# A change to a kernel

A Trainium2 kernel in raw Bass. Each change is traced through the code before it is run; then its result is given, and at the end why.

## The inputs

The reference program's inputs, by name, type and shape:

~~~text
x: float32 [16, 64, 256]
ctx_512: float32 [16, 64, 64]
L0_xattn_Wq: float32 [2048, 256]
L0_xattn_w_kc_q: float32 [16, 128, 192]
L0_xattn_w_kc_kv: float32 [16, 128, 64]
L0_xattn_W_qr: float32 [16, 192, 64]
L0_xattn_W_kr: float32 [16, 64, 64]
L0_xattn_Wo: float32 [256, 2048]
L0_ffn_router_w: float32 [16, 256]
L0_ffn_expert_bias: float32 [16]
L0_ffn_gate_proj: float32 [16, 256, 224]
L0_ffn_up_proj: float32 [16, 256, 224]
L0_ffn_down_proj: float32 [16, 224, 256]
~~~

## The kernel

This version passes the check below. Parts that the changes do not touch are left out, as marked.

~~~python
import math
from contextlib import ExitStack
import numpy as np
import concourse.bass as bass
from concourse import mybir
F32 = mybir.dt.float32
F16 = mybir.dt.float16
I32 = mybir.dt.int32
U32 = mybir.dt.uint32
ALU = mybir.AluOpType
ACT = mybir.ActivationFunctionType
AX = mybir.AxisListType
P = 128
B, S, D = 16, 64, 256
L, DC = 64, 64
H, K, CQ, R = 16, 128, 192, 64
E, F, TOPK = 16, 224, 4
T = B * S // P
IC = D // P
FH = F // 2
NP = H // 2
EPS = 1e-5
HALVES = (slice(0, 64), slice(64, 128))
XR = D + E + 1
CAP = B * S + P
ROWS = E * CAP
PH = 8
SEEN = 5
NT = (B * S * TOPK + PH * P - E) // P + E
UN = 8
BEHIND = 2
XB = 3
SURE = B * S * TOPK // P // UN
CH = 4
NG = -(-(NT + 1) // UN)
NOWHERE = 8192
C_IDN, C_ROPE_C, C_ROPE_S, C_HALF, C_IOTA, C_STEP, C_UPTO, C_G, C_GP, C_FLOOR, C_BASE, C_TRC, C_TRI, C_END = (
    int(v) for v in np.cumsum([0, P, DC, DC, 2, E, E * T, E * E, 1, 1, E, E, E, P]))
def build(nc, x, ctxd, const, wqrp, wkrb, kcqT_a, kcqp_b, wq, kckv, woT, rwT, bias, wgu, wd, out):
    with ExitStack() as es:
        def sb(name, shape, dt=F32):
            return es.enter_context(nc.sbuf_tensor(name, shape, dt))
        def sem(name):
            return es.enter_context(nc.semaphore(name))
        X = sb("X", [P, T, D])
        XNF = sb("XNF", [P, UN * XR])
        XN = XNF[:, 0:T * D].rearrange("p (t i) -> p t i", t=T)
        XNT = sb("XNT", [P, IC, T * P])
        KVD = sb("KVD", [P, B, DC])
        CN = sb("CN", [P, C_END])
        IDN = CN[:, C_IDN:C_IDN + P]
        RC = CN[:, C_ROPE_C:C_ROPE_C + DC]
        RS = CN[:, C_ROPE_S:C_ROPE_S + DC]
        HALF = CN[:, C_HALF:C_HALF + 2]
        IOTA = CN[:, C_IOTA:C_IOTA + E]
        STEP = CN[:, C_STEP:C_STEP + E * T].rearrange("p (e t) -> p e t", e=E)
        UPTO = CN[:, C_UPTO:C_UPTO + E * E].rearrange("p (e f) -> p e f", e=E)
        GCOL = CN[:, C_G:C_G + 1]
        GROW = CN[:, C_GP:C_GP + 1]
        FLOOR = CN[:, C_FLOOR:C_FLOOR + E]
        BASE = CN[:, C_BASE:C_BASE + E]
        TRC = CN[:, C_TRC:C_TRC + E]
        KR = sb("KR", [P, B, DC])
        KVT = sb("KVT", [P, B, L])
        QREG = sb("QREG", [P, H * CQ])
        WQR = QREG[:, NP * CQ:].rearrange("p (q c) -> p q c", q=NP)
        WKR = sb("WKR", [P, NP, P])
        WORK = sb("WORK", [P, 2 * H * K])
        KCA = WORK[:, 0:H * K].rearrange("p (h k) -> p h k", h=H)
        KCB = WORK[:, H * K:H * K + NP * K].rearrange("p (q k) -> p q k", q=NP)
        KT1 = WORK[:, H * K + NP * K:].rearrange("p (b d) -> p b d", d=DC)
        STAGE = sb("STAGE", [P, 2 * H * D])
        WQ = STAGE[:, 0:H * D].rearrange("p (h i) -> p h i", h=H)
        WO = STAGE[:, H * D:].rearrange("p (h i) -> p h i", h=H)
        WD = STAGE[0:FH, :].rearrange("p (e c i) -> p e c i", e=E, c=2)
        KCKV = sb("KCKV", [P, H, DC])
        CA = sb("CA", [P, H, DC])
        CB = sb("CB", [P, NP, 2, DC])
        EK = sb("EK", [P, H, DC])
        M = sb("M", [P, IC, H, DC])
        N = sb("N", [P, NP, D])
        GQ = QREG[:, 0:NP * P].rearrange("p (q n) -> p q n", q=NP)
        PR = WORK[:, 0:1024].rearrange("p (b q l) -> p b q l", b=2, q=NP)
        PT = WORK[:, 1024:2048].rearrange("p (b n) -> p b n", b=2)
        CT = WORK[:, 2048:3072].rearrange("p (q n) -> p q n", q=NP)
        NM = sb("NM", [P, 2, NP])
        SM = sb("SM", [P, 2, NP])
        RI = sb("RI", [P, 2, NP])
        ST6 = sb("ST6", [P, T, 6])
        MV = sb("MV", [P, T, 2])
        VE = sb("VE", [P, T])
        RSTD = sb("RSTD", [P, T])
# ... lines 93 to 96 left out
        MH = sb("MH", [P, 1])
        XE = sb("XE", [P, XB, XR])
        PADR = sb("PADR", [P, XR])
        XN2C = sb("XN2C", [P, IC, P])
        RW = sb("RW", [P, IC, E])
        BI = sb("BI", [P, E])
        LG = sb("LG", [P, E])
# ... lines 104 to 109 left out
        NAT = sb("NAT", [P, TOPK])
        S4 = sb("S4", [P, 1])
        R4 = sb("R4", [P, 1])
        OH = sb("OH", [P, TOPK, E])
        OW = sb("OW", [P, TOPK, E])
        OR = sb("OR", [P, TOPK, E])
        MT = sb("MT", [P, E], F16)
        TRI = sb("TRI", [P, P], F16)
        ONES = sb("ONES", [P, P], F16)
        RUN = sb("RUN", [P, E])
        RK = sb("RK", [P, E])
        PLACE = sb("PLACE", [P, XB, TOPK], I32)
        CMP = sb("CMP", [P, E, T])
        TE = sb("TE", [P, E])
        TR = sb("TR", [P, E])
        CUM = sb("CUM", [P, E, E])
        CS = sb("CS", [P, E])
        CI = sb("CI", [P, E])
        FL = sb("FL", [P, 3, E])
        EG = sb("EG", [P, 3])
        QE = sb("QE", [P, E])
        DQ = sb("DQ", [P, E])
        EXPG = sb("EXPG", [P, 1])
        NEXT = sb("NEXT", [P, 1])
        FROM = sb("FROM", [P, 1])
        BACK = sb("BACK", [P, P])
        MASK = sb("MASK", [P, P])
        DUMMY = sb("DUMMY", [P, 1])
        TAB = sb("TAB", [1, P], I32)
        TABR = sb("TABR", [1, P], I32)
        IDX = sb("IDX", [P, UN], U32)
        XG = XNF[:, :].rearrange("p (u i) -> p u i", u=UN)
        XGT = XNT[:, 0, 0:2 * IC * P].rearrange("p (t c n) -> p t c n", t=2, c=IC)
        YW = WORK[:, 0:UN * D].rearrange("p (u i) -> p u i", u=UN)
        WC = sb("WC", [P, UN])
        ZERO = sb("ZERO", [P, D])
        SUMA = M[:, :, :, :].rearrange("p c h d -> p (c h d)").rearrange("p (c i) -> p c i", c=CH)
        SUMB = N[:, :, :].rearrange("p q i -> p (q i)").rearrange("p (c i) -> p c i", c=CH)
        WGU = sb("WGU", [P, E, IC, 2 * F])
        SG = WORK[:, 3072:3072 + 2 * F].rearrange("p (b f) -> p b f", b=2)
        AC = WORK[:, 3584:3584 + 2 * F].rearrange("p (b f) -> p b f", b=2)
        ACT_T = CA[0:FH, :, :].rearrange("p h d -> p (h d)")[:, 0:4 * P].rearrange("p (b c n) -> p b c n", b=2, c=2)
        bank = [es.enter_context(nc.psum_tensor(f"bank{i}", [P, 512], F32)) for i in range(8)]
        ld = {n: sem(f"ld_{n}") for n in ("x0", "x1", "kv", "const", "qr0", "qr1", "kc0", "kc1", "wq0", "wq1", "wq2", "wq3",
                                          "kckv", "wo0", "wo1", "router", "wgu", "wd")}
        setup = sem("setup")
        ln_stats, ln_aggr, ln_eps, ln_rstd, ln_done = (sem(n) for n in ("ln_stats", "ln_aggr", "ln_eps", "ln_rstd", "ln_done"))
        ropa, ropc = sem("rope_products"), sem("rope_done")
        xt_done, xt_evac = sem("xt_done"), sem("xt_evac")
        kvt_done, kvt_evac = sem("kvt_done"), sem("kvt_evac")
        cb_zero, c_done, c_evac = sem("cb_zero"), sem("c_done"), sem("c_evac")
        ek_done, ek_evac = sem("ek_done"), sem("ek_evac")
        m_done, m_evac = sem("m_done"), sem("m_evac")
        n_done, n_evac = sem("n_done"), sem("n_evac")
# ... lines 164 to 167 left out
        ctx_done, ctx_evac = sem("ctx_done"), sem("ctx_evac")
# ... lines 169 to 178 left out
        casts, mt_done, rk_done, rk = sem("casts"), sem("mt_done"), sem("rk_done"), sem("rank_step")
# ... lines 180 to 187 left out
        rows = nc.dram_tensor("rows", (ROWS + P, XR), F32, kind="Internal").ap()
        odd = nc.dram_tensor("odd", (B * S, D), F32, kind="Internal").ap()
# ... lines 190 to 193 left out
        def no_tile(t):
            return isinstance(t, int) and not 0 <= t < T
# ... lines 196 to 202 left out
        def experts(engine, g, n, least=0, most=E - 1):
# ... lines 204 to 209 left out
        def positive(n):
            return not isinstance(n, int) or n > 0
# ... lines 212 to 215 left out
        def _(sp):
            def part(dst, src, g, n):
                h = slice(n * g, n * g + n)
                return sp.dma_start(dst[:, h, :], src[:, h, :])
            for g in range(2):
                part(WQR, wqrp, g, 4).then_inc(ld[f"qr{g}"], 16)
            for g in range(2):
                part(KCA, kcqT_a, g, 8).then_inc(ld[f"kc{g}"], 16)
                part(KCB, kcqp_b, g, 4).then_inc(ld[f"kc{g}"], 16)
            for g in range(4):
                part(WQ, wq, g, 4).then_inc(ld[f"wq{g}"], 16)
            sp.dma_start(KCKV[:, :, :], kckv).then_inc(ld["kckv"], 16)
            for g in range(2):
                part(WO, woT, g, 8).then_inc(ld[f"wo{g}"], 16)
            sp.dma_start(RW[:, :, :], rwT).then_inc(ld["router"], 16)
            sp.dma_start(BI[:, :], bias).then_inc(ld["router"], 16)
            sp.wait_ge(setup, 5)
            sp.dma_start(rows[0:ROWS, :].rearrange("(e c) i -> c e i", c=CAP)[0:P, :, :],
                         PADR[:, :].unsqueeze(1).to_broadcast([P, E, XR])).then_inc(padded, 16)
            sp.dma_start(rows[ROWS:ROWS + P, :], PADR[:, :]).then_inc(padded, 16)
            sp.dma_start(WGU[:, :, :, :], wgu).then_inc(ld["wgu"], 16)
            sp.wait_ge(m_done, 4)
            sp.wait_ge(n_done, 4)
            sp.dma_start(WD, wd).then_inc(ld["wd"], 16)
            sp.wait_ge(setup, 2)
            sp.dma_start(odd.rearrange("(t p) i -> p t i", p=P), ZERO[:, :].unsqueeze(1).to_broadcast([P, T, D])).then_inc(zeroed, 16)
            def store(t):
                sp.wait_ge(x1_done, t + 1)
# ... lines 244 to 289 left out
        def _(gp):
            gp.memset(ZERO[:, :], 0.0).then_inc(setup, 1)
            gp.memset(MH[:, :], -0.5).then_inc(setup, 1)
            gp.memset(CB[:, :, :, :], 0.0).then_inc(cb_zero, 1)
            gp.memset(NAT[:, :], math.e).then_inc(setup, 1)
            gp.memset(PADR[:, 0:D + E], 0.0).then_inc(setup, 1)
            gp.memset(PADR[:, D + E:XR], float(NOWHERE)).then_inc(setup, 1)
            gp.wait_ge(setup, 2)
            for u in range(2):
                gp.wait_ge(ln_eps, u + 1)
                h = slice(T // 2 * u, T // 2 * (u + 1))
                gp.tensor_tensor(RSTD[:, h], VE[:, h], MH[:, :].to_broadcast([P, T // 2]), ALU.pow).then_inc(ln_rstd, 1)
            gp.wait_ge(ld["kv"], 16)
            gp.wait_ge(ld["const"], 16)
            hd = DC // 2
            for lo in (0, hd):
                src = hd - lo
                gp.tensor_tensor(KT1[:, :, lo:lo + hd], KVD[:, :, src:src + hd],
                                 RS[:, lo:lo + hd].unsqueeze(1).to_broadcast([P, B, hd]), ALU.mult).then_inc(ropa, 1)
            gp.wait_ge(ropc, 1)
            def rstd2(t):
                if no_tile(t):
                    return
                gp.wait_ge(l2_eps, t + 1)
                gp.tensor_tensor(RSTD2[:, :], VE2[:, :], MH[:, :], ALU.pow).then_inc(l2_rstd, 1)
            def top(t):
                if no_tile(t):
# ... lines 317 to 319 left out
                if positive(t):
                    gp.wait_ge(xtra, 4 * t)
                gp.tensor_tensor(X4[:, :], NAT[:, :], D4[:, :], ALU.pow).then_inc(top_exp, 1)
            def place(t, ks=range(TOPK)):
                if no_tile(t):
# ... lines 325 to 372 left out
        def _(act):
            def evac(dst, src):
                return act.activation(dst, src, ACT.Copy)
            def part(dst, src, g, n):
                h = slice(n * g, n * g + n)
                return act.dma_start(dst[:, h, :], src[:, h, :])
            for g in range(2):
                part(WKR, wkrb, g, 4).then_inc(ld[f"qr{g}"], 16)
            for g in range(2):
                part(X, x, g, 4).then_inc(ld[f"x{g}"], 16)
            act.dma_start(CN[:, :], const).then_inc(ld["const"], 16)
            act.dma_start(KVD[:, :, :], ctxd).then_inc(ld["kv"], 16)
            def rotated(g):
                act.wait_ge(c_done, g + 1)
                evac(CA[:, 4 * g:4 * g + 4, :], bank[g][:, 0:256].rearrange("p (h d) -> p h d", h=4)).then_inc(c_evac, 1)
                act.wait_ge(cb_zero, 1)
                for u, lo in enumerate(HALVES):
                    evac(CB[lo, 2 * g:2 * g + 2, u, :],
                         bank[g][lo, 2 * P:2 * P + 2 * DC].rearrange("p (q d) -> p q d", q=2)).then_inc(c_evac, 1)
            def compressed(g):
                act.wait_ge(ek_done, g + 1)
                evac(EK[:, 4 * g:4 * g + 4, :],
                     bank[4 + g][:, 0:256].rearrange("p (h d) -> p h d", h=4)).then_inc(ek_evac, 1)
            def absorbed(g):
                act.wait_ge(m_done, g + 1)
                evac(M[:, :, 4 * g:4 * g + 4, :],
                     bank[g][:, :].rearrange("p (c h d) -> p c h d", c=IC, h=4)).then_inc(m_evac, 1)
            def inputs(g):
                act.wait_ge(xt_done, g + 1)
                evac(XNT[:, :, 2 * g * P:(2 * g + 2) * P],
                     bank[4 + g][:, :].rearrange("p (c n) -> p c n", c=IC)).then_inc(xt_evac, 1)
            for g in range(4):
                rotated(g)
            for g in range(4):
                compressed(g)
            for g in range(4):
                absorbed(g)
                inputs(g)
            act.wait_ge(setup, 2)
            def queries(t, g):
                if no_tile(t):
                    return
                act.wait_ge(g_done, 2 * t + g + 1)
                if positive(t):
                    act.wait_ge(s_done, 2 * t)
                evac(GQ[:, 4 * g:4 * g + 4, :], bank[g][:, :].rearrange("p (q n) -> p q n", q=4)).then_inc(g_evac, 1)
            def exp(t, b):
                if no_tile(t):
                    return
                act.wait_ge(max_done, 2 * t + b + 1)
                if positive(t):
                    act.wait_ge(pt_done, 2 * t + b - 1)
                for q in range(NP):
                    to = q if b == 0 else q ^ 1
                    act.activation(PR[:, b, to, :], bank[2 + b][:, q * L:(q + 1) * L], ACT.Exp, bias=NM[:, b, q:q + 1],
                                   accum_out=SM[:, b, to:to + 1]).then_inc(exp_done, 1)
            def pt(t, b):
                if no_tile(t):
                    return
                act.wait_ge(pt_done, 2 * t + b + 1)
                if positive(t):
                    act.wait_ge(ctx_done, 2 * t)
                evac(PT[:, b, :], bank[2 + b][:, :]).then_inc(pt_evac, 1)
            def latent(t, b):
                if no_tile(t):
                    return
                act.wait_ge(ctx_done, 2 * t + 2)
                if positive(t):
                    act.wait_ge(out_done, t)
                to = CT[:, :, 64 * b:64 * b + 64].rearrange("p (j r) s -> p j r s", r=2)
                if b:
                    to = to[:, :, ::-1, :]
                evac(to, bank[4 + b][:, :].rearrange("p (j r s) -> p j r s", j=NP // 2, r=2)).then_inc(ctx_evac, 1)
            def xt2(t):
                if no_tile(t):
                    return
                act.wait_ge(xt2_done, t + 1)
                if positive(t):
                    act.wait_ge(lg_done, t)
                evac(XN2C[:, :, :], bank[7][:, 0:D].rearrange("p (c n) -> p c n", c=IC)).then_inc(xt2_evac, 1)
            def step(i):
                xt2(i - 2)
                exp(i, 0)
                exp(i, 1)
                pt(i, 0)
                if i == T - 1:
                    act.wait_ge(setup, 5)
                    act.activation(DUMMY[:, :], PADR[:, 0:1], ACT.Silu).then_inc(warm, 1)
                queries(i + 1, 0)
                pt(i, 1)
                queries(i + 1, 1)
                if i < T - 1:
                    latent(i, 0)
                    latent(i, 1)
            queries(0, 0)
            queries(0, 1)
            for i in range(T):
                step(i)
            def index(q, j):
# ... lines 472 to 546 left out
        def _(dve):
            def output_weights(j):
                dve.wait_ge(n_done, j + 1)
                dve.tensor_copy(N[:, 2 * j:2 * j + 2, :],
                                bank[(6, 7, 4, 5)[j]][:, :].rearrange("p (h o) -> p h o", h=2)).then_inc(n_evac, 1)
            for u in range(2):
                half = range(T // 2 * u, T // 2 * (u + 1))
                dve.wait_ge(ld[f"x{u}"], 16)
                for t in half:
                    dve.bn_stats(ST6[:, t, :], X[:, t, :]).then_inc(ln_stats, 1)
                for t in half:
                    dve.wait_ge(ln_stats, t + 1)
                    dve.bn_aggr(MV[:, t, :], ST6[:, t, :]).then_inc(ln_aggr, 1)
                dve.wait_ge(ln_aggr, T // 2 * (u + 1))
                dve.tensor_scalar(VE[:, half.start:half.stop], MV[:, half.start:half.stop, 1], EPS, None,
                                  ALU.add).then_inc(ln_eps, 1)
            def normalize(u):
                dve.wait_ge(ln_rstd, u + 1)
                for t in range(T // 2 * u, T // 2 * (u + 1)):
                    dve.tensor_scalar(XN[:, t, :], X[:, t, :], MV[:, t, 0:1], RSTD[:, t:t + 1],
                                      ALU.subtract, ALU.mult).then_inc(ln_done, 1)
            normalize(0)
            dve.wait_ge(ld["kv"], 16)
            dve.wait_ge(ld["const"], 16)
            dve.tensor_tensor(KR[:, :, :], KVD[:, :, :], RC[:, :].unsqueeze(1).to_broadcast([P, B, DC]),
                              ALU.mult).then_inc(ropa, 1)
            dve.wait_ge(ropa, 3)
            dve.tensor_tensor(KR[:, :, :], KR[:, :, :], KT1[:, :, :], ALU.add).then_inc(ropc, 1)
            normalize(1)
            dve.wait_ge(kvt_done, 1)
            for v in range(2):
                dve.tensor_copy(KVT[:, :, :].rearrange("p (c v) l -> p v c l", v=2)[:, v, :, :],
                                bank[4 + v][:, :].rearrange("p (c l) -> p c l", c=B // 2)).then_inc(kvt_evac, 1)
            dve.wait_ge(setup, 2)
            def maximum(t, b):
                if no_tile(t):
                    return
                dve.wait_ge(s_done, 2 * t + b + 1)
                dve.tensor_reduce(NM[:, b, :], bank[2 + b][:, :].rearrange("p (q l) -> p q l", q=NP), AX.X, ALU.max,
                                  negate=True).then_inc(max_done, 1)
            def norm(t, b):
                if no_tile(t):
                    return
                u = 2 * t + b
                dve.wait_ge(exp_done, NP * (u + 1))
                dve.reciprocal(RI[:, b, :], SM[:, b, :]).then_inc(rcp_done, 1)
                dve.wait_ge(rcp_done, u + 1)
                dve.tensor_tensor(PR[:, b, :, :], PR[:, b, :, :], RI[:, b, :].unsqueeze(2).to_broadcast([P, NP, L]),
                                  ALU.mult).then_inc(norm_done, 1)
# ... lines 596 to 598 left out
            def residual(t):
                if no_tile(t):
                    return
                dve.wait_ge(out_done, t + 1)
                xt = X[:, bass.ds(t, 1), :].rearrange("p a i -> p (a i)")
                dve.tensor_tensor(xt, bank[6][:, 0:D], xt, ALU.add).then_inc(x1_done, 1)
                wait_alone(x1_done, t + 1)
                dve.bn_stats(ST62[:, :], xt).then_inc(l2_stats, 1)
                wait_alone(l2_stats, t + 1)
                dve.bn_aggr(MV2[:, :], ST62[:, :]).then_inc(l2_aggr, 1)
                dve.wait_ge(l2_aggr, t + 1)
                dve.tensor_scalar(VE2[:, :], MV2[:, 1:2], EPS, None, ALU.add).then_inc(l2_eps, 1)
            def norm2(t):
                if no_tile(t):
                    return
                dve.wait_ge(l2_rstd, t + 1)
                k = t % XB
                if t >= XB:
                    dve.wait_ge(xt2_done, t - XB + 1)
                    dve.wait_ge(sent[k], 16 * TOPK * (t // XB))
                    dve.tensor_scalar(XE[:, k, D + E:XR], XE[:, k, D + E:XR], float(XB * P), None, ALU.add).then_inc(tok_done, 1)
                dve.tensor_scalar(XE[:, k, 0:D], X[:, t, :], MV2[:, 0:1], RSTD2[:, :], ALU.subtract, ALU.mult).then_inc(l2_done, 1)
# ... lines 621 to 659 left out
            def weights(t):
                if no_tile(t):
                    return
                weights_scale(t)
                weights_place(t)
                weights_sum(t)
            def tally(t):
                if no_tile(t):
                    return
                if positive(t):
                    dve.wait_ge(rk, 2 * t)
                if t >= SEEN:
                    dve.wait_ge(floored, 1)
                dve.wait_ge(rk_done, t + 1)
                dve.tensor_tensor(RK[:, :], bank[6][:, D + P:D + P + E], RUN[:, :], ALU.add).then_inc(rk, 1)
                dve.wait_ge(rk, 2 * t + 1)
                dve.tensor_tensor(RUN[:, :], bank[6][:, D + P + E:D + P + 2 * E], RUN[:, :], ALU.add).then_inc(rk_read, 1)
                dve.tensor_tensor(OR[:, :, :], OH[:, :, :], RK[:, :].unsqueeze(1).to_broadcast([P, TOPK, E]),
                                  ALU.mult).then_inc(rk, 1)
                dve.wait_ge(rk, 2 * t + 2)
                if t >= XB:
                    dve.wait_ge(sent[t % XB], 16 * TOPK * (t // XB))
                with nc.allow_low_precision(reason="a sum of one whole number and of zeros is exact"):
                    dve.tensor_reduce(PLACE[:, t % XB, :], OR[:, :, :], AX.X, ALU.add).then_inc(place_done, 1)
                if t == SEEN - 1:
                    dve.wait_ge(rk_read, t + 1)
                    dve.tensor_tensor(RUN[:, :], RUN[:, :], FLOOR, ALU.max).then_inc(floored, 1)
            def step(i, first=False):
                maximum(i, 0)
                maximum(i, 1)
                if first:
                    for j in range(4):
                        output_weights(j)
                router(i - 2)
                norm(i, 0)
                residual(i - 1)
                norm(i, 1)
                norm2(i - 1)
                weights(i - 2)
                tally(i - 2)
            dve.tensor_copy(TRI[:, :], CN[:, C_TRI:C_TRI + P]).then_inc(casts, 1)
            dve.memset(ONES[:, :], 1.0).then_inc(casts, 1)
            dve.tensor_copy(RUN[:, :], STEP[:, :, 0]).then_inc(casts, 1)
            dve.memset(DQ[:, E - 1:E], float(2 * ROWS)).then_inc(casts, 1)
            for k in range(XB):
                dve.tensor_scalar(XE[:, k, D + E:XR], GCOL, float(k * P), None, ALU.add).then_inc(casts, 1)
            dve.wait_ge(casts, 4 + XB)
            for i in range(T):
                step(i, first=(i == 0))
            def weight(q, j, e):
                g = UN * q + j
                if outside(g):
                    return
                dve.wait_ge(gathered[j % UN], nth_gather(q, j))
                if positive(g - UN + 1):
                    dve.wait_ge(scaled, g - UN + 1)
                dve.tensor_copy(WC[:, j % UN:j % UN + 1], XG[:, j % UN, bass.ds(D + e, 1)]).then_inc(wc_done, 1)
# ... lines 717 to 774 left out
            def tables():
                dve.wait_ge(tab_done, 1)
                dve.tensor_copy(TABR[:, :], bank[7][0:1, P:2 * P]).then_inc(tab_ready, 1)
                dve.tensor_copy(TAB[:, PH:P - 1], bank[7][0:1, PH:P - 1]).then_inc(tab_ready, 1)
                dve.wait_ge(tab_ready, 4)
                dve.wait_ge(tab_done, 2)
                dve.tensor_scalar(MASK[:, :], bank[6][:, 0:P], GCOL, float(NOWHERE), ALU.is_gt, ALU.mult).then_inc(mask_ready, 1)
# ... lines 782 to 824 left out
            for c in range(CH):
                for a in range(2):
                    dve.wait_ge(part_in[a][c], 16)
                dve.tensor_tensor(SUMA[:, c, :], SUMA[:, c, :], SUMB[:, c, :], ALU.add).then_inc(summed, 1)
        @block.tensor
        def _(pe):
            def rotated(g):
                pe.wait_ge(ld[f"qr{g // 2}"], 32)
                for q in range(2 * g, 2 * g + 2):
                    o = (q % 2) * P
                    for u in HALVES:
                        pe.matmul(bank[g][u, o:o + P], WQR[:, q, u], WKR[:, q, :], start=True, stop=True)
                    o = 2 * P + (q % 2) * DC
                    for u in HALVES:
                        last = pe.matmul(bank[g][u, o:o + DC], WQR[:, q, P:CQ], WKR[:, q, u], start=True, stop=True)
                last.then_inc(c_done, 1)
            def compressed(g):
                pe.wait_ge(ld[f"kc{g // 2}"], 32)
                pe.wait_ge(c_evac, 3 * g + 3)
                for q in range(2 * g, 2 * g + 2):
                    o = (q % 2) * P
                    for v in range(2):
                        to = slice(o + v * DC, o + (v + 1) * DC)
                        for u in HALVES:
                            pe.matmul(bank[4 + g][u, to], KCB[:, q, u], CB[:, q, v, :], start=True, stop=False)
                        for u in HALVES:
                            last = pe.matmul(bank[4 + g][u, to], KCA[:, 2 * q + v, u], CA[:, 2 * q + v, :],
                                             start=False, stop=True)
                last.then_inc(ek_done, 1)
            def absorbed(g):
                pe.wait_ge(ld[f"wq{g}"], 16)
                pe.wait_ge(ek_evac, g + 1)
                for h in range(4 * g, 4 * g + 4):
                    for c in range(IC):
                        o = (4 * c + h % 4) * DC
                        for u in HALVES:
                            last = pe.matmul(bank[g][u, o:o + DC], WQ[:, h, c * P + u.start:c * P + u.stop], EK[:, h, :],
                                             start=True, stop=True)
                last.then_inc(m_done, 1)
            def inputs(g):
                pe.wait_ge(ld["const"], 16)
                pe.wait_ge(ek_evac, g + 1)
                pe.wait_ge(ln_done, 2 * g + 2)
                for t in (2 * g, 2 * g + 1):
                    for c in range(IC):
                        o = c * 2 * P + (t % 2) * P
                        last = pe.transpose(bank[4 + g][:, o:o + P], XN[:, t, c * P:(c + 1) * P], IDN)
                last.then_inc(xt_done, 1)
            def contexts():
                pe.wait_ge(ropc, 1)
                pe.wait_ge(xt_evac, 2)
                for b in range(B):
                    rows = HALVES[b % 2]
                    for u in HALVES:
                        last = pe.matmul(bank[4 + b % 2][u, (b // 2) * L:(b // 2 + 1) * L], KR[rows, b, :], IDN[rows, rows],
                                         start=True, stop=True)
                last.then_inc(kvt_done, 1)
            def output_weights(j):
                pe.wait_ge(ld["kckv"], 16)
                pe.wait_ge(ld[f"wo{j // 2}"], 16)
                pe.wait_ge(xt_evac, 4)
                pe.wait_ge(kvt_evac, 2)
                for h2 in range(2):
                    for p2 in range(2):
                        h = 4 * j + 2 * p2 + h2
                        last = pe.matmul(bank[(6, 7, 4, 5)[j]][64 * p2:64 * p2 + 64, h2 * D:(h2 + 1) * D], KCKV[:, h, :],
                                         WO[:, h, :], start=True, stop=True)
                last.then_inc(n_done, 1)
            pe.wait_ge(setup, 1)
            for _ in range(7):
                pe.matmul(bank[7][:, 0:D], ZERO[:, 0:P], ZERO[:, :], start=True, stop=True)
            for g in range(4):
                rotated(g)
            for g in range(4):
                compressed(g)
            for g in range(4):
                absorbed(g)
                inputs(g)
            contexts()
            def query(t, g, q):
                if no_tile(t):
                    return
                if q == 0 and positive(t):
                    pe.wait_ge(g_evac, 2 * t + g - 1)
                h = 8 * g + 2 * q
                for c in range(IC):
                    last = pe.matmul(bank[g][:, q * P:(q + 1) * P], M[:, c, h:h + 2, :].rearrange("p h d -> p (h d)"),
                                     XNT[:, c, bass.ts(t, P)], start=(c == 0), stop=(c == IC - 1))
                if q == 3:
                    last.then_inc(g_done, 1)
            def score(t, q):
                if no_tile(t):
                    return
                if q == 0 and positive(t):
                    pe.wait_ge(pt_evac, 2 * t)
                elif q == 0:
                    pe.wait_ge(kvt_evac, 2)
                if q in (0, 4):
                    pe.wait_ge(g_evac, 2 * t + 1 + q // 4)
                for b in range(2):
                    for lo in (0, 64):
                        to = lo if b == 0 else 64 - lo
                        m = pe.matmul(bank[2 + b][to:to + 64, q * L:(q + 1) * L], GQ[lo:lo + 64, q, 64 * b:64 * b + 64],
                                      KVT[lo:lo + 64, 2 * t + b, :], start=True, stop=True)
                if q == NP - 1:
                    m.then_inc(s_done, 2)
            def transposed(t, b):
                if no_tile(t):
                    return
                pe.wait_ge(norm_done, 2 * t + b + 1)
                for j in range(4):
                    last = pe.transpose(bank[2 + b][:, j * P:(j + 1) * P],
                                        PR[:, b, 2 * j:2 * j + 2, :].rearrange("p q l -> p (q l)"), IDN)
                last.then_inc(pt_done, 1)
            def attend(t):
                if no_tile(t):
                    return
                pe.wait_ge(pt_evac, 2 * t + 2)
                if positive(t):
                    pe.wait_ge(ctx_evac, 2 * t)
                for b in range(2):
                    for lo in (0, 64):
                        to = lo if b == 0 else 64 - lo
                        m = pe.matmul(bank[4 + b][to:to + 64, :],
                                      KR[lo:lo + 64, 2 * t + b, :],
                                      PT[lo:lo + 64, b, :], start=True, stop=True)
                m.then_inc(ctx_done, 2)
            def project(t, q):
                if no_tile(t):
                    return
                if q == 0:
                    pe.wait_ge(ctx_evac, 2 * t + 2)
                    if positive(t):
                        pe.wait_ge(x1_done, t)
                    if positive(t - 1):
                        pe.wait_ge(rk_read, t - 1)
                m = pe.matmul(bank[6][:, 0:D], CT[:, q, :], N[:, q, :], start=(q == 0), stop=(q == NP - 1))
                if q == NP - 1:
                    m.then_inc(out_done, 1)
            def route(t):
                if no_tile(t):
                    return
                pe.wait_ge(l2_done, t + 1)
                if positive(t):
                    pe.wait_ge(lg_read, t)
                for c in range(IC):
                    last = pe.transpose(bank[7][:, c * P:(c + 1) * P], XE[:, t % XB, c * P:(c + 1) * P], IDN)
                last.then_inc(xt2_done, 1)
            def logits(t):
                if no_tile(t):
                    return
                pe.wait_ge(xt2_evac, t + 1)
                if not positive(t):
                    pe.wait_ge(ld["router"], 32)
                for c in range(IC):
                    last = pe.matmul(bank[7][:, D:D + E], XN2C[:, c, :], RW[:, c, :], start=(c == 0), stop=(c == IC - 1))
                last.then_inc(lg_done, 1)
            def ranks(t):
                if no_tile(t):
                    return
                pe.wait_ge(mt_done, t + 1)
                if positive(t):
                    pe.wait_ge(rk_read, t)
                pe.matmul(bank[6][:, D + P:D + P + E], TRI[:, :], MT[:, :], start=True, stop=True)
                pe.matmul(bank[6][:, D + P + E:D + P + 2 * E], ONES[:, :], MT[:, :], start=True, stop=True).then_inc(rk_done, 1)
            def step(i, first=False):
                for q in range(NP):
                    score(i, q)
                route(i - 2)
                if first:
                    for j in range(4):
                        output_weights(j)
                for q in range(2):
                    project(i - 1, q)
                logits(i - 2)
                for q in range(2, NP):
                    project(i - 1, q)
                transposed(i, 0)
                for q in range(4):
                    query(i + 1, 0, q)
                transposed(i, 1)
                for q in range(4):
                    query(i + 1, 1, q)
                if not no_tile(i - 1):
                    pe.wait_ge(x1_done, i)
                ranks(i - 2)
                if first:
                    pe.wait_ge(n_evac, 4)
                attend(i)
            pe.wait_ge(setup, 2)
            for g in range(2):
                pe.wait_ge(m_evac, 2 * g + 2)
                pe.wait_ge(xt_evac, 1)
                for q in range(4):
                    query(0, g, q)
            for i in range(T):
                step(i, first=(i == 0))
            def tables():
                pe.wait_ge(lg_read, T)
                pe.wait_ge(rk_read, T)
                pe.wait_ge(tb, 15)
                pe.matmul(bank[7][0:1, 0:P], EXPG[:, :], IDN, start=True, stop=True)
                pe.matmul(bank[7][0:1, P:2 * P], FROM[:, :], IDN, start=True, stop=True).then_inc(tab_done, 1)
                pe.wait_ge(tb, 16)
                pe.matmul(bank[6][:, 0:P], BACK[:, :], IDN, start=True, stop=True).then_inc(tab_done, 1)
            pe.wait_ge(ld["wgu"], 16)
            pe.wait_ge(ld["wd"], 16)
            def turn(q, j):
# ... lines 1033 to 1132 left out
_OUT = ((B, S, D), "float32")
def kernel(**inputs):
# ... lines 1135 to 1137 left out
    def w(name):
        return a["L0_xattn_" + name]
# ... lines 1140 to 1151 left out
    const = np.concatenate([np.eye(P, dtype=np.float32), np.concatenate([cos, cos]), np.concatenate([sin, sin]),
                            np.repeat(np.eye(2, dtype=np.float32), P // 2, axis=0),
                            np.tile(np.arange(E, dtype=np.float32), (P, 1)),
                            np.tile((np.arange(E)[:, None] * CAP + np.arange(T) * P).astype(np.float32).reshape(1, E * T), (P, 1)),
                            np.tile(upto.reshape(1, E * E), (P, 1)),
                            np.arange(P, dtype=np.float32).reshape(P, 1), P * (np.arange(P, dtype=np.float32) - (PH - 1)).reshape(P, 1), np.tile(phase, (P, 1)), ahead], axis=1)
# ... lines 1158 to 1179 left out
    args = [nc.dram_tensor(k, v.shape, mybir.dt.from_np(v.dtype), kind="ExternalInput").ap() for k, v in arrays.items()]
    res = nc.dram_tensor("out", (B * S, D), F32, kind="ExternalOutput").ap()
# ... lines 1182 to 1185 left out
~~~

## The check

Each version is built for the chip and then run in the instruction-level simulator with its race detector on. The run must end, and the outputs must be finite and agree with the reference within bounds. A version can fail by a data race, a semaphore race, a deadlock, NaN or inf, wrong values, a read of memory that it has not written, or a refusal by the build. The simulator fills memory that was never written with NaN and refuses most reads of bytes that still belong to an earlier tile.

## Change 1, to the kernel above

~~~diff
--- before.py
+++ after.py
@@ -26,6 +26,7 @@
 ROWS = E * CAP
 PH = 8
 SEEN = 5
+FIRST = 2
 NT = (B * S * TOPK + PH * P - E) // P + E
 UN = 8
 BEHIND = 2
@@ -150,14 +151,14 @@
         AC = WORK[:, 3584:3584 + 2 * F].rearrange("p (b f) -> p b f", b=2)
         ACT_T = CA[0:FH, :, :].rearrange("p h d -> p (h d)")[:, 0:4 * P].rearrange("p (b c n) -> p b c n", b=2, c=2)
         bank = [es.enter_context(nc.psum_tensor(f"bank{i}", [P, 512], F32)) for i in range(8)]
-        ld = {n: sem(f"ld_{n}") for n in ("x0", "x1", "kv", "const", "qr0", "qr1", "kc0", "kc1", "wq0", "wq1", "wq2", "wq3",
+        ld = {n: sem(f"ld_{n}") for n in ("x0", "x1", "kv", "const0", "const1", "qr0", "qr1", "kc0", "kc1", "wq0", "wq1", "wq2", "wq3",
                                           "kckv", "wo0", "wo1", "router", "wgu", "wd")}
         setup = sem("setup")
         ln_stats, ln_aggr, ln_eps, ln_rstd, ln_done = (sem(n) for n in ("ln_stats", "ln_aggr", "ln_eps", "ln_rstd", "ln_done"))
         ropa, ropc = sem("rope_products"), sem("rope_done")
         xt_done, xt_evac = sem("xt_done"), sem("xt_evac")
         kvt_done, kvt_evac = sem("kvt_done"), sem("kvt_evac")
-        cb_zero, c_done, c_evac = sem("cb_zero"), sem("c_done"), sem("c_evac")
+        cb_zero, c_done, ca_evac, cb_evac = sem("cb_zero"), sem("c_done"), sem("ca_evac"), sem("cb_evac")
         ek_done, ek_evac = sem("ek_done"), sem("ek_evac")
         m_done, m_evac = sem("m_done"), sem("m_evac")
         n_done, n_evac = sem("n_done"), sem("n_evac")
@@ -220,13 +221,14 @@
             for g in range(2):
                 part(WQR, wqrp, g, 4).then_inc(ld[f"qr{g}"], 16)
             for g in range(2):
-                part(KCA, kcqT_a, g, 8).then_inc(ld[f"kc{g}"], 16)
                 part(KCB, kcqp_b, g, 4).then_inc(ld[f"kc{g}"], 16)
             for g in range(4):
                 part(WQ, wq, g, 4).then_inc(ld[f"wq{g}"], 16)
             sp.dma_start(KCKV[:, :, :], kckv).then_inc(ld["kckv"], 16)
             for g in range(2):
                 part(WO, woT, g, 8).then_inc(ld[f"wo{g}"], 16)
+            sp.dma_start(X[:, FIRST:T, :], x[:, FIRST:T, :]).then_inc(ld["x1"], 16)
+            sp.dma_start(CN[:, C_HALF:], const[:, C_HALF:]).then_inc(ld["const1"], 16)
             sp.dma_start(RW[:, :, :], rwT).then_inc(ld["router"], 16)
             sp.dma_start(BI[:, :], bias).then_inc(ld["router"], 16)
             sp.wait_ge(setup, 5)
@@ -295,18 +297,19 @@
             gp.memset(PADR[:, 0:D + E], 0.0).then_inc(setup, 1)
             gp.memset(PADR[:, D + E:XR], float(NOWHERE)).then_inc(setup, 1)
             gp.wait_ge(setup, 2)
-            for u in range(2):
+            def rstd(u, h):
                 gp.wait_ge(ln_eps, u + 1)
-                h = slice(T // 2 * u, T // 2 * (u + 1))
-                gp.tensor_tensor(RSTD[:, h], VE[:, h], MH[:, :].to_broadcast([P, T // 2]), ALU.pow).then_inc(ln_rstd, 1)
+                gp.tensor_tensor(RSTD[:, h], VE[:, h], MH[:, :].to_broadcast([P, h.stop - h.start]), ALU.pow).then_inc(ln_rstd, 1)
+            rstd(0, slice(0, FIRST))
             gp.wait_ge(ld["kv"], 16)
-            gp.wait_ge(ld["const"], 16)
+            gp.wait_ge(ld["const0"], 16)
             hd = DC // 2
             for lo in (0, hd):
                 src = hd - lo
                 gp.tensor_tensor(KT1[:, :, lo:lo + hd], KVD[:, :, src:src + hd],
                                  RS[:, lo:lo + hd].unsqueeze(1).to_broadcast([P, B, hd]), ALU.mult).then_inc(ropa, 1)
             gp.wait_ge(ropc, 1)
+            rstd(1, slice(FIRST, T))
             def rstd2(t):
                 if no_tile(t):
                     return
@@ -379,16 +382,13 @@
             for g in range(2):
                 part(WKR, wkrb, g, 4).then_inc(ld[f"qr{g}"], 16)
             for g in range(2):
-                part(X, x, g, 4).then_inc(ld[f"x{g}"], 16)
-            act.dma_start(CN[:, :], const).then_inc(ld["const"], 16)
+                part(KCA, kcqT_a, g, 8).then_inc(ld[f"kc{g}"], 16)
+            act.dma_start(X[:, 0:FIRST, :], x[:, 0:FIRST, :]).then_inc(ld["x0"], 16)
+            act.dma_start(CN[:, 0:C_HALF], const[:, 0:C_HALF]).then_inc(ld["const0"], 16)
             act.dma_start(KVD[:, :, :], ctxd).then_inc(ld["kv"], 16)
             def rotated(g):
                 act.wait_ge(c_done, g + 1)
-                evac(CA[:, 4 * g:4 * g + 4, :], bank[g][:, 0:256].rearrange("p (h d) -> p h d", h=4)).then_inc(c_evac, 1)
-                act.wait_ge(cb_zero, 1)
-                for u, lo in enumerate(HALVES):
-                    evac(CB[lo, 2 * g:2 * g + 2, u, :],
-                         bank[g][lo, 2 * P:2 * P + 2 * DC].rearrange("p (q d) -> p q d", q=2)).then_inc(c_evac, 1)
+                evac(CA[:, 4 * g:4 * g + 4, :], bank[g][:, 0:256].rearrange("p (h d) -> p h d", h=4)).then_inc(ca_evac, 1)
             def compressed(g):
                 act.wait_ge(ek_done, g + 1)
                 evac(EK[:, 4 * g:4 * g + 4, :],
@@ -400,14 +400,15 @@
             def inputs(g):
                 act.wait_ge(xt_done, g + 1)
                 evac(XNT[:, :, 2 * g * P:(2 * g + 2) * P],
-                     bank[4 + g][:, :].rearrange("p (c n) -> p c n", c=IC)).then_inc(xt_evac, 1)
+                     bank[(4, 7, 6, 7)[g]][:, :].rearrange("p (c n) -> p c n", c=IC)).then_inc(xt_evac, 1)
             for g in range(4):
                 rotated(g)
             for g in range(4):
                 compressed(g)
-            for g in range(4):
-                absorbed(g)
-                inputs(g)
+            absorbed(0)
+            absorbed(1)
+            inputs(0)
+            absorbed(2)
             act.wait_ge(setup, 2)
             def queries(t, g):
                 if no_tile(t):
@@ -461,10 +462,15 @@
                 queries(i + 1, 0)
                 pt(i, 1)
                 queries(i + 1, 1)
+                if i < 2:
+                    inputs(2 * i + 1)
                 if i < T - 1:
                     latent(i, 0)
                     latent(i, 1)
+                if i == 0:
+                    inputs(2)
             queries(0, 0)
+            absorbed(3)
             queries(0, 1)
             for i in range(T):
                 step(i)
@@ -548,35 +554,42 @@
             def output_weights(j):
                 dve.wait_ge(n_done, j + 1)
                 dve.tensor_copy(N[:, 2 * j:2 * j + 2, :],
-                                bank[(6, 7, 4, 5)[j]][:, :].rearrange("p (h o) -> p h o", h=2)).then_inc(n_evac, 1)
-            for u in range(2):
-                half = range(T // 2 * u, T // 2 * (u + 1))
+                                bank[6 + j % 2][:, :].rearrange("p (h o) -> p h o", h=2)).then_inc(n_evac, 1)
+            def statistics(u, some):
                 dve.wait_ge(ld[f"x{u}"], 16)
-                for t in half:
+                for t in some:
                     dve.bn_stats(ST6[:, t, :], X[:, t, :]).then_inc(ln_stats, 1)
-                for t in half:
+                for t in some:
                     dve.wait_ge(ln_stats, t + 1)
                     dve.bn_aggr(MV[:, t, :], ST6[:, t, :]).then_inc(ln_aggr, 1)
-                dve.wait_ge(ln_aggr, T // 2 * (u + 1))
-                dve.tensor_scalar(VE[:, half.start:half.stop], MV[:, half.start:half.stop, 1], EPS, None,
+                dve.wait_ge(ln_aggr, some.stop)
+                dve.tensor_scalar(VE[:, some.start:some.stop], MV[:, some.start:some.stop, 1], EPS, None,
                                   ALU.add).then_inc(ln_eps, 1)
-            def normalize(u):
+            def normalize(u, some):
                 dve.wait_ge(ln_rstd, u + 1)
-                for t in range(T // 2 * u, T // 2 * (u + 1)):
+                for t in some:
                     dve.tensor_scalar(XN[:, t, :], X[:, t, :], MV[:, t, 0:1], RSTD[:, t:t + 1],
                                       ALU.subtract, ALU.mult).then_inc(ln_done, 1)
-            normalize(0)
+            dve.wait_ge(cb_zero, 1)
+            for g in range(4):
+                dve.wait_ge(c_done, g + 1)
+                for u, lo in enumerate(HALVES):
+                    dve.tensor_copy(CB[lo, 2 * g:2 * g + 2, u, :],
+                                    bank[4 + g][lo, 2 * P:2 * P + 2 * DC].rearrange("p (q d) -> p q d", q=2)).then_inc(cb_evac, 1)
+            statistics(0, range(0, FIRST))
+            normalize(0, range(0, FIRST))
             dve.wait_ge(ld["kv"], 16)
-            dve.wait_ge(ld["const"], 16)
+            dve.wait_ge(ld["const0"], 16)
             dve.tensor_tensor(KR[:, :, :], KVD[:, :, :], RC[:, :].unsqueeze(1).to_broadcast([P, B, DC]),
                               ALU.mult).then_inc(ropa, 1)
             dve.wait_ge(ropa, 3)
             dve.tensor_tensor(KR[:, :, :], KR[:, :, :], KT1[:, :, :], ALU.add).then_inc(ropc, 1)
-            normalize(1)
             dve.wait_ge(kvt_done, 1)
             for v in range(2):
                 dve.tensor_copy(KVT[:, :, :].rearrange("p (c v) l -> p v c l", v=2)[:, v, :, :],
-                                bank[4 + v][:, :].rearrange("p (c l) -> p c l", c=B // 2)).then_inc(kvt_evac, 1)
+                                bank[6 + v][:, :].rearrange("p (c l) -> p c l", c=B // 2)).then_inc(kvt_evac, 1)
+            output_weights(0)
+            output_weights(1)
             dve.wait_ge(setup, 2)
             def maximum(t, b):
                 if no_tile(t):
@@ -688,22 +701,30 @@
                 maximum(i, 0)
                 maximum(i, 1)
                 if first:
-                    for j in range(4):
-                        output_weights(j)
+                    output_weights(2)
+                    output_weights(3)
+                    statistics(1, range(FIRST, T))
                 router(i - 2)
                 norm(i, 0)
+                if first:
+                    normalize(1, range(FIRST, T // 2))
                 residual(i - 1)
                 norm(i, 1)
+                if first:
+                    normalize(1, range(T // 2, T))
+                    routing_constants()
                 norm2(i - 1)
                 weights(i - 2)
                 tally(i - 2)
-            dve.tensor_copy(TRI[:, :], CN[:, C_TRI:C_TRI + P]).then_inc(casts, 1)
-            dve.memset(ONES[:, :], 1.0).then_inc(casts, 1)
-            dve.tensor_copy(RUN[:, :], STEP[:, :, 0]).then_inc(casts, 1)
-            dve.memset(DQ[:, E - 1:E], float(2 * ROWS)).then_inc(casts, 1)
-            for k in range(XB):
-                dve.tensor_scalar(XE[:, k, D + E:XR], GCOL, float(k * P), None, ALU.add).then_inc(casts, 1)
-            dve.wait_ge(casts, 4 + XB)
+            def routing_constants():
+                dve.wait_ge(ld["const1"], 16)
+                dve.tensor_copy(TRI[:, :], CN[:, C_TRI:C_TRI + P]).then_inc(casts, 1)
+                dve.memset(ONES[:, :], 1.0).then_inc(casts, 1)
+                dve.tensor_copy(RUN[:, :], STEP[:, :, 0]).then_inc(casts, 1)
+                dve.memset(DQ[:, E - 1:E], float(2 * ROWS)).then_inc(casts, 1)
+                for k in range(XB):
+                    dve.tensor_scalar(XE[:, k, D + E:XR], GCOL, float(k * P), None, ALU.add).then_inc(casts, 1)
+                dve.wait_ge(casts, 4 + XB)
             for i in range(T):
                 step(i, first=(i == 0))
             def weight(q, j, e):
@@ -836,11 +857,12 @@
                         pe.matmul(bank[g][u, o:o + P], WQR[:, q, u], WKR[:, q, :], start=True, stop=True)
                     o = 2 * P + (q % 2) * DC
                     for u in HALVES:
-                        last = pe.matmul(bank[g][u, o:o + DC], WQR[:, q, P:CQ], WKR[:, q, u], start=True, stop=True)
+                        last = pe.matmul(bank[4 + g][u, o:o + DC], WQR[:, q, P:CQ], WKR[:, q, u], start=True, stop=True)
                 last.then_inc(c_done, 1)
             def compressed(g):
                 pe.wait_ge(ld[f"kc{g // 2}"], 32)
-                pe.wait_ge(c_evac, 3 * g + 3)
+                pe.wait_ge(ca_evac, g + 1)
+                pe.wait_ge(cb_evac, 2 * g + 2)
                 for q in range(2 * g, 2 * g + 2):
                     o = (q % 2) * P
                     for v in range(2):
@@ -862,50 +884,56 @@
                                              start=True, stop=True)
                 last.then_inc(m_done, 1)
             def inputs(g):
-                pe.wait_ge(ld["const"], 16)
-                pe.wait_ge(ek_evac, g + 1)
+                pe.wait_ge(ld["const0"], 16)
                 pe.wait_ge(ln_done, 2 * g + 2)
+                if g == 0:
+                    pe.wait_ge(ek_evac, 1)
+                elif g == 3:
+                    pe.wait_ge(xt_evac, 2)
+                else:
+                    pe.wait_ge(n_evac, 4)
                 for t in (2 * g, 2 * g + 1):
                     for c in range(IC):
                         o = c * 2 * P + (t % 2) * P
-                        last = pe.transpose(bank[4 + g][:, o:o + P], XN[:, t, c * P:(c + 1) * P], IDN)
+                        last = pe.transpose(bank[(4, 7, 6, 7)[g]][:, o:o + P], XN[:, t, c * P:(c + 1) * P], IDN)
                 last.then_inc(xt_done, 1)
             def contexts():
                 pe.wait_ge(ropc, 1)
-                pe.wait_ge(xt_evac, 2)
+                pe.wait_ge(ek_evac, 4)
                 for b in range(B):
                     rows = HALVES[b % 2]
                     for u in HALVES:
-                        last = pe.matmul(bank[4 + b % 2][u, (b // 2) * L:(b // 2 + 1) * L], KR[rows, b, :], IDN[rows, rows],
+                        last = pe.matmul(bank[6 + b % 2][u, (b // 2) * L:(b // 2 + 1) * L], KR[rows, b, :], IDN[rows, rows],
                                          start=True, stop=True)
                 last.then_inc(kvt_done, 1)
             def output_weights(j):
                 pe.wait_ge(ld["kckv"], 16)
                 pe.wait_ge(ld[f"wo{j // 2}"], 16)
-                pe.wait_ge(xt_evac, 4)
-                pe.wait_ge(kvt_evac, 2)
+                if j < 2:
+                    pe.wait_ge(kvt_evac, j + 1)
+                else:
+                    pe.wait_ge(n_evac, j - 1)
                 for h2 in range(2):
                     for p2 in range(2):
                         h = 4 * j + 2 * p2 + h2
-                        last = pe.matmul(bank[(6, 7, 4, 5)[j]][64 * p2:64 * p2 + 64, h2 * D:(h2 + 1) * D], KCKV[:, h, :],
+                        last = pe.matmul(bank[6 + j % 2][64 * p2:64 * p2 + 64, h2 * D:(h2 + 1) * D], KCKV[:, h, :],
                                          WO[:, h, :], start=True, stop=True)
                 last.then_inc(n_done, 1)
             pe.wait_ge(setup, 1)
-            for _ in range(7):
+            for _ in range(6):
                 pe.matmul(bank[7][:, 0:D], ZERO[:, 0:P], ZERO[:, :], start=True, stop=True)
             for g in range(4):
                 rotated(g)
             for g in range(4):
                 compressed(g)
-            for g in range(4):
-                absorbed(g)
-                inputs(g)
-            contexts()
             def query(t, g, q):
                 if no_tile(t):
                     return
                 if q == 0 and positive(t):
                     pe.wait_ge(g_evac, 2 * t + g - 1)
+                if q == 0:
+                    pe.wait_ge(m_evac, 2 * g + 2)
+                    pe.wait_ge(xt_evac, t // 2 + 1)
                 h = 8 * g + 2 * q
                 for c in range(IC):
                     last = pe.matmul(bank[g][:, q * P:(q + 1) * P], M[:, c, h:h + 2, :].rearrange("p h d -> p (h d)"),
@@ -956,6 +984,8 @@
                     pe.wait_ge(ctx_evac, 2 * t + 2)
                     if positive(t):
                         pe.wait_ge(x1_done, t)
+                    else:
+                        pe.wait_ge(xt_evac, 3)
                     if positive(t - 1):
                         pe.wait_ge(rk_read, t - 1)
                 m = pe.matmul(bank[6][:, 0:D], CT[:, q, :], N[:, q, :], start=(q == 0), stop=(q == NP - 1))
@@ -967,6 +997,8 @@
                 pe.wait_ge(l2_done, t + 1)
                 if positive(t):
                     pe.wait_ge(lg_read, t)
+                else:
+                    pe.wait_ge(xt_evac, 4)
                 for c in range(IC):
                     last = pe.transpose(bank[7][:, c * P:(c + 1) * P], XE[:, t % XB, c * P:(c + 1) * P], IDN)
                 last.then_inc(xt2_done, 1)
@@ -992,8 +1024,7 @@
                     score(i, q)
                 route(i - 2)
                 if first:
-                    for j in range(4):
-                        output_weights(j)
+                    output_weights(3)
                 for q in range(2):
                     project(i - 1, q)
                 logits(i - 2)
@@ -1005,18 +1036,28 @@
                 transposed(i, 1)
                 for q in range(4):
                     query(i + 1, 1, q)
+                if i < 2:
+                    inputs(2 * i + 1)
+                if first:
+                    inputs(2)
                 if not no_tile(i - 1):
                     pe.wait_ge(x1_done, i)
                 ranks(i - 2)
-                if first:
-                    pe.wait_ge(n_evac, 4)
                 attend(i)
             pe.wait_ge(setup, 2)
-            for g in range(2):
-                pe.wait_ge(m_evac, 2 * g + 2)
-                pe.wait_ge(xt_evac, 1)
-                for q in range(4):
-                    query(0, g, q)
+            absorbed(0)
+            absorbed(1)
+            inputs(0)
+            absorbed(2)
+            for q in range(4):
+                query(0, 0, q)
+            absorbed(3)
+            contexts()
+            output_weights(0)
+            output_weights(1)
+            for q in range(4):
+                query(0, 1, q)
+            output_weights(2)
             for i in range(T):
                 step(i, first=(i == 0))
             def tables():
~~~

### Trace

1. The hunks in order.
   - `FIRST = 2` is added. `ld["const"]` splits into `const0` and `const1`. `c_evac` splits into `ca_evac` (ACT) and `cb_evac` (DVE).
   - SP: loses the KCA loads; gains X tiles 2..7 (`x1`) and `CN[:, C_HALF:]` (`const1`).
   - GpSimd: `rstd(0, 0:2)` comes before KT1 and `rstd(1, 2:8)` after `ropc`.
   - ACT: loads KCA, X tiles 0..1 and const0. The CB evacuation goes; XNT evacuation uses banks (4,7,6,7) and is spread over the prologue and steps 0 and 1.
   - DVE: copies CB from bank 4+g. Statistics, normalization, `output_weights` and the constants are reordered; KVT comes from banks 6 and 7, and N from 6 + j%2.
   - PE: the second rotated product goes to bank 4+g. Contexts, output weights and inputs change banks and waits; `query`, `project` and `route` gain waits; the warm-up falls to 6 matmuls.

2. Loads. `kc0` and `kc1` each receive 16 from SP (KCB) and 16 from ACT (KCA). `pe.wait_ge(ld[f"kc{g // 2}"], 32)` needs the whole sum, so partial engine completions cannot satisfy it. `x0`, `x1`, `const0` and `const1` each have one DMA and waits for 16. X and CN are cut without gap or overlap: tiles 0:2 and 2:8, columns 0:C_HALF and C_HALF:C_END.

3. Who reads each CN part? IDN, RC and RS lie below C_HALF. PE waits const0 in `inputs(0)`, before `contexts()`; DVE and GpSimd wait it before RC and RS. TRI, STEP and GCOL lie above; `routing_constants()` opens with `dve.wait_ge(ld["const1"], 16)`. It is called in DVE step 0, while `router(0)`, `norm2(0)` and `tally(0)` come in steps 2, 1 and 2. PE reads TRI and ONES after `mt_done`, from later DVE work. The function is defined before the loop that calls it. Elided CN readers cannot be checked.

4. CB path. PE `rotated(g)` writes bank g, then bank 4+g columns 256..383, and `last` is the final matmul; the Trainium skill's TensorE page says matmuls complete in program order, so `c_done` = g+1 covers both. ACT reads bank g and DVE bank 4+g, so neither shares a bank. DVE makes two copies per g, and `compressed(g)` waits `ca_evac` g+1 and `cb_evac` 2g+2: for g=0, 1 and 2; for g=3, 4 and 8. Bank 4+g is thus fully read before PE rewrites it. DVE waits `cb_zero` before overwriting the memset. Source and destination halves both start at partition 0 or 64, and PSUM is read only, which DVE may do.

5. Does accumulation in `compressed` suffer from the data at columns 256+? A start flag clears only bits in that bank and quadrants, and those columns are already copied. For each v both halves start and then both accumulate, with no start between within one half. It closes.

6. Prologue banks. PE: absorbed(0), absorbed(1), inputs(0) in bank 4, absorbed(2), query(0,0), absorbed(3), contexts, weights 0 and 1, query(0,1), weights 2. inputs(0) waits `ek_evac` 1, so EK has left bank 4. query(0,0) writes bank 0 after `m_evac` 2 and `xt_evac` 1, with heads 0..7 present. ACT runs absorbed(0), absorbed(1), inputs(0), absorbed(2), queries(0,0), absorbed(3), queries(0,1): the same relative order, so no cross wait. query(0,1) waits `m_evac` 4, which also frees banks 2 and 3 for `score(0)`.

7. Contexts write banks 6 and 7 after `ek_evac` 4, when EK groups 2 and 3 have been read. Each 64-row tile keeps its own bank, so row tiles do not share one. KVT copy v=0 reads bank 6 and raises `kvt_evac` to 1; weights 0 wait 1 for bank 6 and weights 1 wait 2 for bank 7. Weights 2 wait `n_evac` 1 (bank 6) and weights 3 wait `n_evac` 2 (bank 7). DVE evacuates 0 and 1 before its loop, 2 and 3 in step 0.

8. Could the early part deadlock? DVE: CB, statistics(0), normalize(0), KR, KVT, N0, N1. PE needs `ln_done` 2, then `ropc`; GpSimd supplies `ln_rstd` 1 without waiting for tiles 2..7, and KT1 before `ropc`. Its `rstd(1)` waits `ropc` 1 and `ln_eps` 2. DVE raises `ln_eps` to 2 in step 0, behind the maxima, N2 and N3 and needing `x1`, and SP issues that load with no wait before it. No cycle.

9. Step 0. PE: score(0), weights 3, transposed(0,0), query(1,0), transposed(0,1), query(1,1), inputs(1), inputs(2), attend(0). DVE: maxima, N2, N3 (`n_done` 3, 4), statistics(1), norm(0,0), normalize 2..3 (`ln_done` 4), norm(0,1), normalize 4..7 (`ln_done` 8), constants. inputs(1) needs 4 and inputs(2) needs 6; both need `n_evac` 4, which frees banks 7 and 6. ACT: both exps, pt(0,0), queries(1,0), pt(0,1), queries(1,1), inputs(1), both latents, inputs(2). attend needs `pt_evac` 2, raised before ACT waits `xt_done` 2. PE does not need ACT's inputs(2) in this step, so the latents before it are safe.

10. The removed `pe.wait_ge(n_evac, 4)` before `attend` protected banks 4 and 5, formerly used by weights 2 and 3. Those now use 6 and 7. Bank 4 was freed by `xt_evac` 1 and bank 5 by `ek_evac` 4. N itself is still ordered for project(0) by the `n_evac` 4 wait inside inputs(1).

11. Step 1. project(0) writes bank 6 after `ctx_evac` 2 and `xt_evac` 3; ACT's third XNT evacuation is exactly inputs(2). query(2) waits `xt_evac` 2. inputs(3) writes bank 7 after `xt_evac` 2 and `ln_done` 8. ACT evacuates it after queries(2,1), before latent(1). project(0) precedes inputs(3) on PE, and its `xt_evac` 3 comes from ACT step 0, so no circle. route(0), step 2, waits `xt_evac` 4 before bank 7.

12. Middle and last trips: query(4) in step 3 waits 3, query(6) in step 5 and query(7) in step 6 wait 4, matching tiles 2g and 2g+1 per evacuation. query(8) returns through `no_tile`. ACT writes XNT columns 256..511 in step 0 while tile 1 uses 128..255, so they are disjoint.

13. DVE dependencies on itself: `bn_aggr` waits `ln_stats` t+1, VE waits `ln_aggr` 2 then 8, and normalize waits `ln_rstd` 1 then 2. The VE and RSTD slices are 0:2 and 2:8, with MH broadcast to 2 and 6 columns. KCA in WORK is read before `ek_done`; PR overwrites it only after scores that follow on PE. WD overwrites STAGE only after `m_done` 4 and `n_done` 4, which PE reaches without WD.

14. No fault is met in the printed lines. The riskiest new access is PE reuse of banks 6 and 7 among contexts, weights, inputs, project and route. The waits of steps 7, 9 and 11, `pe.wait_ge(n_evac, 4)`, `pe.wait_ge(xt_evac, 3)` and `pe.wait_ge(xt_evac, 4)` among them, close it. What remains is elided code that may still name an old semaphore or read late constants. The forecast is a pass.

Verdict before the run: it passes the check (chance of passing: 88 in 100).

### Result

The version passed the check.

## Why change 1 passed

A near version failed with a data race:

~~~text
PsumBankConflict: PSUM bank conflict (core 0): PE WRITE(bank4) and the earlier Activation READ(bank4) both use PSUM bank 4, partitions 0-31, and nothing orders them: the earlier instruction is Activation instruction #44 and engine PE is only synchronized with Activation instructions through #43.
Prior Instruction I-1157 : ACT Activation wait:S[ctx_done]>=2 out=[dt.float32@WORK_set+2048:[[4096, 128], [128, 8], [1, 64]]] in=[dt.float32@bank4_set:[[512, 128], [1, 512]], 0, 1, 0] func=ActivationFunctionType.Copy  update:S[ctx_evac]++1
[cut]
~~~

From that version to this one (the hunks that bear on the fault; 2 others are left out):

~~~diff
--- before.py
+++ after.py
@@ -401,5 +401,5 @@
                 act.wait_ge(xt_done, g + 1)
                 evac(XNT[:, :, 2 * g * P:(2 * g + 2) * P],
-                     bank[4 + g % 2][:, :].rearrange("p (c n) -> p c n", c=IC)).then_inc(xt_evac, 1)
+                     bank[(4, 7, 6, 7)[g]][:, :].rearrange("p (c n) -> p c n", c=IC)).then_inc(xt_evac, 1)
             for g in range(4):
                 rotated(g)
@@ -454,7 +454,4 @@
             def step(i):
                 xt2(i - 2)
-                if i == 1:
-                    inputs(2)
-                    inputs(3)
                 exp(i, 0)
                 exp(i, 1)
@@ -888,12 +887,14 @@
                 pe.wait_ge(ld["const0"], 16)
                 pe.wait_ge(ln_done, 2 * g + 2)
-                if g < 2:
-                    pe.wait_ge(ek_evac, g + 1)
+                if g == 0:
+                    pe.wait_ge(ek_evac, 1)
+                elif g == 3:
+                    pe.wait_ge(xt_evac, 2)
                 else:
-                    pe.wait_ge(xt_evac, g - 1)
+                    pe.wait_ge(n_evac, 4)
                 for t in (2 * g, 2 * g + 1):
                     for c in range(IC):
                         o = c * 2 * P + (t % 2) * P
-                        last = pe.transpose(bank[4 + g % 2][:, o:o + P], XN[:, t, c * P:(c + 1) * P], IDN)
+                        last = pe.transpose(bank[(4, 7, 6, 7)[g]][:, o:o + P], XN[:, t, c * P:(c + 1) * P], IDN)
                 last.then_inc(xt_done, 1)
             def contexts():
@@ -982,7 +983,8 @@
                 if q == 0:
                     pe.wait_ge(ctx_evac, 2 * t + 2)
-                    pe.wait_ge(n_evac, 4)
                     if positive(t):
                         pe.wait_ge(x1_done, t)
+                    else:
+                        pe.wait_ge(xt_evac, 3)
                     if positive(t - 1):
                         pe.wait_ge(rk_read, t - 1)
@@ -1022,7 +1026,4 @@
                 if first:
                     output_weights(3)
-                if i == 1:
-                    inputs(2)
-                    inputs(3)
                 for q in range(2):
                     project(i - 1, q)
@@ -1036,11 +1037,11 @@
                 for q in range(4):
                     query(i + 1, 1, q)
+                if i < 2:
+                    inputs(2 * i + 1)
                 if first:
-                    inputs(1)
+                    inputs(2)
                 if not no_tile(i - 1):
                     pe.wait_ge(x1_done, i)
                 ranks(i - 2)
-                if first:
-                    pe.wait_ge(xt_evac, 2)
                 attend(i)
             pe.wait_ge(setup, 2)
~~~

The easiest place to break is the PSUM bank that `inputs(2)` fills. Banks 4 and 5 already carry `attend(0)`, which ACT reads in `latent(0, 0)` and `latent(0, 1)`.

In the near version PE ran `inputs(2)` early in step 1, after the scores, into `bank[4 + g % 2]`, bank 4; the only ACT count it waits on itself is `pe.wait_ge(xt_evac, g - 1)`, value 1. ACT had read bank 4 in step 0 behind `ctx_done` 2, and `pe.wait_ge(ctx_evac, 2 * t + 2)` in `project(0)` came after `inputs(2)`. The message names that ACT read (wait `ctx_done`>=2, update `ctx_evac`) against a PE write to bank 4. PE was synchronized only through ACT instruction #43, likely the evacuation of `inputs(1)`, since `pe.wait_ge(xt_evac, 2)` before `attend(0)` is the PE wait that reaches furthest into ACT's work; the later `pt_evac` and `g_evac` waits in `score(1, q)` are for evacuations by `pt(0, 1)` and `queries(1, 1)`. The PE instruction is not shown, but `inputs(2)` is the only PE write to bank 4 that the printed lines put between `attend(0)` and that wait in `project(0)`.

The passing version uses `bank[(4, 7, 6, 7)[g]]`, so `inputs(2)` writes bank 6 in step 0, after `pe.wait_ge(n_evac, 4)`. `project(0)` waits `xt_evac` 3 before reusing bank 6. Within the loop over tiles bank 4 then goes only from `attend` to `latent`, ordered by `pe.wait_ge(ctx_evac, 2 * t)`. The deciding rule comes from the message: two engines' accesses to one bank and quadrant need an order. The PSUM page agrees.

On a chip. No chip run of this version is shown, and a pass in the simulator leaves that open.

The trace in hindsight. The forecast was right. Steps 9 to 11 decided it: they find banks 6 and 7 for the late `inputs`, and the waits `n_evac` 4, `xt_evac` 2, 3 and 4 that free them. A gap remains: step 10 closes bank 4 before `attend(0)`, but no step says that the late `inputs` must avoid ACT's unfinished `latent` reads of banks 4 and 5, which was the near version's fault. Steps 3 and 14 left open late readers of CN and old semaphore names in left-out lines; the pass settles those for this simulator run.

To carry over. When a PE write is moved later in a software pipeline, list every engine that reads the target bank by then, and find ahead of the write the wait that shows PE that this read is complete, on that reader's own completion count or on the count of an engine that had itself waited for it; a wait on an earlier evacuation of the bank is not enough.
